# Bank layout of the last pair's value accumulation, and its normalise-and-project tail

A Trainium2 kernel in Tile, reviewed for correctness before it was run.

## The reference

~~~python
import numpy as np
import jax
import jax.numpy as jnp
def _softmax(x, axis=-1):
    return jax.nn.softmax(x, axis=axis)
def _gelu(x):
    return jax.nn.gelu(x, approximate=True)
def _silu(x):
    return jax.nn.silu(x)
def _sigmoid(x):
    return jax.nn.sigmoid(x)
def _layernorm(x, axis=-1, eps=1e-5):
    m = jnp.mean(x, axis=axis, keepdims=True)
    v = jnp.var(x, axis=axis, keepdims=True)
    return (x - m) / jnp.sqrt(v + eps)
def _scatter_add(tgt, idx, src, axis=0):
    return tgt.at[idx].add(src)
def _segment_sum(src, seg, n):
    return jax.ops.segment_sum(src, seg, n)
kernel_name = 'mk_conv_seq_d2_conv_nhwc96_6575f0'
def setup_inputs(seed: int = 0):
    np.random.seed(seed)
    _w = jnp.asarray
    def _rec_inputs():
        import jax
        import jax.numpy as jnp
        _gk = jax.random.key(seed)
        x = -0.0001732 + 1 * jax.random.normal(jax.random.fold_in(_gk, 1), (4, 128, 96, 96), jnp.float32)
        return x
    x = _rec_inputs()
    def _L0_conv_setup():
        import jax, jax.numpy as jnp
        import numpy as np
        B, C, CI, H, W = (4, 128, 64, 96, 96)
        SS = 2
        BN_EPS = 1e-05
        def conv1x1(x, w, b):
            return jnp.einsum('bchw,oc->bohw', x, w) + b[None, :, None, None]
        def maxpool2(x):
            b, c, h, w = x.shape
            return x.reshape(b, c, h // 2, 2, w // 2, 2).max(axis=(3, 5))
        key = jax.random.key(seed)
        ks = jax.random.split(key, 12)
        s_in = 1.0 / np.sqrt(C)
        s_ci = 1.0 / np.sqrt(CI)
        return {'x': jax.random.normal(ks[0], (B, C, H, W), jnp.float32), 'g_w': jax.random.normal(ks[1], (CI, C), jnp.float32) * s_in, 'g_b': jax.random.normal(ks[2], (CI,), jnp.float32) * 0.01, 'theta_w': jax.random.normal(ks[3], (CI, C), jnp.float32) * s_in, 'theta_b': jax.random.normal(ks[4], (CI,), jnp.float32) * 0.01, 'phi_w': jax.random.normal(ks[5], (CI, C), jnp.float32) * s_in, 'phi_b': jax.random.normal(ks[6], (CI,), jnp.float32) * 0.01, 'W_w': jax.random.normal(ks[7], (C, CI), jnp.float32) * s_ci, 'W_b': jax.random.normal(ks[8], (C,), jnp.float32) * 0.01, 'bn_gamma': jax.random.normal(ks[9], (C,), jnp.float32) * 0.1 + 1.0, 'bn_beta': jax.random.normal(ks[10], (C,), jnp.float32) * 0.1, 'bn_mean': jax.random.normal(ks[11], (C,), jnp.float32) * 0.1, 'bn_var': jax.random.uniform(jax.random.fold_in(key, 99), (C,), jnp.float32, 0.5, 1.5)}
    _L0_conv_all = _L0_conv_setup()
    _L0_conv_in = {k: v for k, v in _L0_conv_all.items() if k in ('g_w', 'g_b', 'theta_w', 'theta_b', 'phi_w', 'phi_b', 'W_w', 'W_b', 'bn_gamma', 'bn_beta', 'bn_mean', 'bn_var', )}
    del _L0_conv_all
    def _L1_conv_setup():
        import jax, jax.numpy as jnp
        import numpy as np
        B, C, CI, H, W = (4, 128, 64, 96, 96)
        SS = 2
        BN_EPS = 1e-05
        def conv1x1(x, w, b):
            return jnp.einsum('bchw,oc->bohw', x, w) + b[None, :, None, None]
        def maxpool2(x):
            b, c, h, w = x.shape
            return x.reshape(b, c, h // 2, 2, w // 2, 2).max(axis=(3, 5))
        key = jax.random.key(seed)
        ks = jax.random.split(key, 12)
        s_in = 1.0 / np.sqrt(C)
        s_ci = 1.0 / np.sqrt(CI)
        return {'x': jax.random.normal(ks[0], (B, C, H, W), jnp.float32), 'g_w': jax.random.normal(ks[1], (CI, C), jnp.float32) * s_in, 'g_b': jax.random.normal(ks[2], (CI,), jnp.float32) * 0.01, 'theta_w': jax.random.normal(ks[3], (CI, C), jnp.float32) * s_in, 'theta_b': jax.random.normal(ks[4], (CI,), jnp.float32) * 0.01, 'phi_w': jax.random.normal(ks[5], (CI, C), jnp.float32) * s_in, 'phi_b': jax.random.normal(ks[6], (CI,), jnp.float32) * 0.01, 'W_w': jax.random.normal(ks[7], (C, CI), jnp.float32) * s_ci, 'W_b': jax.random.normal(ks[8], (C,), jnp.float32) * 0.01, 'bn_gamma': jax.random.normal(ks[9], (C,), jnp.float32) * 0.1 + 1.0, 'bn_beta': jax.random.normal(ks[10], (C,), jnp.float32) * 0.1, 'bn_mean': jax.random.normal(ks[11], (C,), jnp.float32) * 0.1, 'bn_var': jax.random.uniform(jax.random.fold_in(key, 99), (C,), jnp.float32, 0.5, 1.5)}
    _L1_conv_all = _L1_conv_setup()
    _L1_conv_in = {k: v for k, v in _L1_conv_all.items() if k in ('g_w', 'g_b', 'theta_w', 'theta_b', 'phi_w', 'phi_b', 'W_w', 'W_b', 'bn_gamma', 'bn_beta', 'bn_mean', 'bn_var', )}
    del _L1_conv_all
    return {
        "x": x,
        "L0_conv_g_w": _L0_conv_in["g_w"],
        "L0_conv_g_b": _L0_conv_in["g_b"],
        "L0_conv_theta_w": _L0_conv_in["theta_w"],
        "L0_conv_theta_b": _L0_conv_in["theta_b"],
        "L0_conv_phi_w": _L0_conv_in["phi_w"],
        "L0_conv_phi_b": _L0_conv_in["phi_b"],
        "L0_conv_W_w": _L0_conv_in["W_w"],
        "L0_conv_W_b": _L0_conv_in["W_b"],
        "L0_conv_bn_gamma": _L0_conv_in["bn_gamma"],
        "L0_conv_bn_beta": _L0_conv_in["bn_beta"],
        "L0_conv_bn_mean": _L0_conv_in["bn_mean"],
        "L0_conv_bn_var": _L0_conv_in["bn_var"],
        "L1_conv_g_w": _L1_conv_in["g_w"],
        "L1_conv_g_b": _L1_conv_in["g_b"],
        "L1_conv_theta_w": _L1_conv_in["theta_w"],
        "L1_conv_theta_b": _L1_conv_in["theta_b"],
        "L1_conv_phi_w": _L1_conv_in["phi_w"],
        "L1_conv_phi_b": _L1_conv_in["phi_b"],
        "L1_conv_W_w": _L1_conv_in["W_w"],
        "L1_conv_W_b": _L1_conv_in["W_b"],
        "L1_conv_bn_gamma": _L1_conv_in["bn_gamma"],
        "L1_conv_bn_beta": _L1_conv_in["bn_beta"],
        "L1_conv_bn_mean": _L1_conv_in["bn_mean"],
        "L1_conv_bn_var": _L1_conv_in["bn_var"],
    }
def reference(x, L0_conv_g_w, L0_conv_g_b, L0_conv_theta_w, L0_conv_theta_b, L0_conv_phi_w, L0_conv_phi_b, L0_conv_W_w, L0_conv_W_b, L0_conv_bn_gamma, L0_conv_bn_beta, L0_conv_bn_mean, L0_conv_bn_var, L1_conv_g_w, L1_conv_g_b, L1_conv_theta_w, L1_conv_theta_b, L1_conv_phi_w, L1_conv_phi_b, L1_conv_W_w, L1_conv_W_b, L1_conv_bn_gamma, L1_conv_bn_beta, L1_conv_bn_mean, L1_conv_bn_var):
    import jax
    import jax.numpy as jnp
    def _L0_conv_ref(x, g_w, g_b, theta_w, theta_b, phi_w, phi_b, W_w, W_b, bn_gamma, bn_beta, bn_mean, bn_var):
        import jax, jax.numpy as jnp
        import numpy as np
        B, C, CI, H, W = (4, 128, 64, 96, 96)
        SS = 2
        BN_EPS = 1e-05
        def conv1x1(x, w, b):
            return jnp.einsum('bchw,oc->bohw', x, w) + b[None, :, None, None]
        def maxpool2(x):
            b, c, h, w = x.shape
            return x.reshape(b, c, h // 2, 2, w // 2, 2).max(axis=(3, 5))
        b = x.shape[0]
        g_x = maxpool2(conv1x1(x, g_w, g_b)).reshape(b, CI, -1).transpose(0, 2, 1)
        theta_x = conv1x1(x, theta_w, theta_b).reshape(b, CI, -1).transpose(0, 2, 1)
        phi_x = maxpool2(conv1x1(x, phi_w, phi_b)).reshape(b, CI, -1)
        f = jnp.einsum('bqc,bck->bqk', theta_x, phi_x)
        attn = jax.nn.softmax(f, axis=-1)
        y = jnp.einsum('bqk,bkc->bqc', attn, g_x)
        y = y.transpose(0, 2, 1).reshape(b, CI, H, W)
        W_y = conv1x1(y, W_w, W_b)
        inv = bn_gamma * jax.lax.rsqrt(bn_var + BN_EPS)
        W_y = W_y * inv[None, :, None, None] + (bn_beta - bn_mean * inv)[None, :, None, None]
        return W_y + x
    def _L1_conv_ref(x, g_w, g_b, theta_w, theta_b, phi_w, phi_b, W_w, W_b, bn_gamma, bn_beta, bn_mean, bn_var):
        import jax, jax.numpy as jnp
        import numpy as np
        B, C, CI, H, W = (4, 128, 64, 96, 96)
        SS = 2
        BN_EPS = 1e-05
        def conv1x1(x, w, b):
            return jnp.einsum('bchw,oc->bohw', x, w) + b[None, :, None, None]
        def maxpool2(x):
            b, c, h, w = x.shape
            return x.reshape(b, c, h // 2, 2, w // 2, 2).max(axis=(3, 5))
        b = x.shape[0]
        g_x = maxpool2(conv1x1(x, g_w, g_b)).reshape(b, CI, -1).transpose(0, 2, 1)
        theta_x = conv1x1(x, theta_w, theta_b).reshape(b, CI, -1).transpose(0, 2, 1)
        phi_x = maxpool2(conv1x1(x, phi_w, phi_b)).reshape(b, CI, -1)
        f = jnp.einsum('bqc,bck->bqk', theta_x, phi_x)
        attn = jax.nn.softmax(f, axis=-1)
        y = jnp.einsum('bqk,bkc->bqc', attn, g_x)
        y = y.transpose(0, 2, 1).reshape(b, CI, H, W)
        W_y = conv1x1(y, W_w, W_b)
        inv = bn_gamma * jax.lax.rsqrt(bn_var + BN_EPS)
        W_y = W_y * inv[None, :, None, None] + (bn_beta - bn_mean * inv)[None, :, None, None]
        return W_y + x
    def _gn(v, G=32, eps=1e-5):
        B_, H_, W_, C_ = v.shape
        g = v.reshape(B_, H_, W_, G, C_ // G)
        m = jnp.mean(g, axis=(1, 2, 4), keepdims=True)
        s = jnp.var(g, axis=(1, 2, 4), keepdims=True)
        return ((g - m) / jnp.sqrt(s + eps)).reshape(v.shape)
    def _ln_c(v, eps=1e-6):
        m = jnp.mean(v, axis=-1, keepdims=True)
        s = jnp.var(v, axis=-1, keepdims=True)
        return (v - m) / jnp.sqrt(s + eps)
    def _ln_t(v, eps=1e-5):
        m = jnp.mean(v, axis=-1, keepdims=True)
        s = jnp.var(v, axis=-1, keepdims=True)
        return (v - m) / jnp.sqrt(s + eps)
    def _to_tokens(v):
        B_, H_, W_, C_ = v.shape
        return v.reshape(B_, H_ * W_, C_)
    def _from_tokens(t, like):
        return t.reshape(like.shape)
    x = _L0_conv_ref(x, L0_conv_g_w, L0_conv_g_b, L0_conv_theta_w, L0_conv_theta_b, L0_conv_phi_w, L0_conv_phi_b, L0_conv_W_w, L0_conv_W_b, L0_conv_bn_gamma, L0_conv_bn_beta, L0_conv_bn_mean, L0_conv_bn_var)
    x = _L1_conv_ref(x, L1_conv_g_w, L1_conv_g_b, L1_conv_theta_w, L1_conv_theta_b, L1_conv_phi_w, L1_conv_phi_b, L1_conv_W_w, L1_conv_W_b, L1_conv_bn_gamma, L1_conv_bn_beta, L1_conv_bn_mean, L1_conv_bn_var)
    return x
~~~

## The kernel before

This version passed the check below.

Parts that the change does not touch are left out, as marked.

~~~python
from contextlib import ExitStack
import concourse.bass as bass
import concourse.tile as tile
from concourse import mybir
from concourse.bass import ts
from concourse.masks import make_identity
from concourse._compat import with_exitstack
F32 = mybir.dt.float32
I32 = mybir.dt.int32
AF = mybir.ActivationFunctionType
ALU = mybir.AluOpType
AX = mybir.AxisListType
PSUM = bass.MemoryType.PSUM
P = 128
B, C, CI, H, W = 4, 128, 64, 96, 96
HW = H * W
NK = (H // 2) * (W // 2)
QT = 512
NQ = HW // QT
KT = 128
NKT = NK // KT
GT = 6
CC = 4 * W
MC = 384
NMC = NK // MC
BN_EPS = 1e-5
PARAMS = ["g_w", "g_b", "theta_w", "theta_b", "phi_w", "phi_b", "W_w", "W_b",
          "bn_gamma", "bn_beta", "bn_mean", "bn_var"]
PT = 2 * QT
NP = HW // PT
KB = 2
NB = NKT // KB
FIRST = 7
NU = 4
UB = 3
UN = 4 * W
UK = UN // 4
TB = NKT // 2
STEPS = (8, 9, 11, 12, 14, 17, 20, 23)
THETAS = 6
ALONE = (1, 10)
LOADS = (4, 12)
STORE = 3
DRAIN = 15
MIX = 22
FOLDS = (8, 9, 11, 12, 15), (17, 18, 20, 21, 24)
HALVES = (11, 1)
SOON = 8
NORM, PROJECT = (1, 11), (3, 13)
PREPARE = (1, 4, 10)
SQ = 32
EXPS = 5
WARM = (5, 3)
EXTRA = 6
CYCLE = 2 * NB
ORDER = ((0, 0), (1, 0), (0, 1), (2, 0), (1, 1), (3, 0), (2, 1), (3, 1))
SHIFT = 35.0
SUM_MIN, SUM_MAX = 1e-20, 1e30
NEWTON, NEWTON_LOW = 14, 2.0**-20
NEWTONS = (16, 18, 22, 25, 34, 36, 43, 52, 54, 58, 61, 70, 72, 79, 82, 88, 90, 94)
RESIDUAL, GROWTH = 4e-12, 16384.0
@with_exitstack
def shifted_blocks(ctx: ExitStack, tc: tile.TileContext, x: bass.AP, layers, out: bass.AP, flag):
    nc = tc.nc
    const = ctx.enter_context(tc.tile_pool(name="const", bufs=1))
    prep = ctx.enter_context(tc.tile_pool(name="prep", bufs=1))
    xp = ctx.enter_context(tc.tile_pool(name="xp", bufs=3))
    kvp = ctx.enter_context(tc.tile_pool(name="kvp", bufs=2))
    work = ctx.enter_context(tc.tile_pool(name="work", bufs=2))
    rowp = ctx.enter_context(
        tc.tile_pool(name="rowp", bufs=2, space=bass.MemoryType.DRAM)
    )
    ps_sc = ctx.enter_context(tc.tile_pool(name="ps_sc", bufs=2, space=PSUM))
    ps_av = ctx.enter_context(tc.tile_pool(name="ps_av", bufs=1, space=PSUM))
    ps_misc = ctx.enter_context(tc.tile_pool(name="ps_misc", bufs=2, space=PSUM))
# ... lines 76 to 78 left out
    ident = const.tile([P, P], F32, name="ident")
    make_identity(nc, ident)
    eps = const.tile([P, 1], F32, name="eps")
    nc.vector.memset(eps, BN_EPS)
    nshift = const.tile([P, 1], F32, name="nshift")
    nc.vector.memset(nshift, -SHIFT)
    ones = const.tile([P, CI], F32, name="ones")
    nc.vector.memset(ones, 1.0)
    extra = len(ORDER) * NP + 1
    notes = const.tile([P, extra + 2, 2], F32, name="notes")
    nc.vector.memset(notes, 0.0)
    square_rows = const.tile([SQ, P], F32, name="square_rows")
    stage = const.tile([P, NK], F32, name="stage")
    pooled = const.tile([P, UB * UK], F32, name="pooled")
    pooled_g = const.tile([P, 2, UB * UK], F32, name="pooled_g")
    sums = [const.tile([P, 2, UN], F32, name=f"sums_{i}") for i in range(2)]
    parts = const.tile([P, SQ], F32, name="parts")
    nc.vector.memset(parts, 1.0)
    limits = const.tile([P, 2], F32, name="limits")
    for i, limit in enumerate((SUM_MAX, 1.0 / SUM_MIN)):
        nc.vector.memset(limits[:, i : i + 1], limit)
    def new_x(b):
        return xp.tile([C, HW], F32, tag="x", name=f"x_{b}")
# ... lines 102 to 115 left out
    def transposed(src, rows, cols, name, ps=None):
        if ps is None:
            ps = ps_misc.tile([P, QT], F32, tag="misc", name=f"{name}_ps")
        nc.tensor.transpose(ps[:cols, :rows], src, ident[:rows, :rows])
        t = const.tile([cols, rows], F32, name=name)
# ... lines 121 to 128 left out
    class Layer:
        def __init__(self, l, p):
            self.l, self.p, self.col = l, p, {}
        def load_gphi(self, engines):
            self.gphi_nat = prep.tile([2 * CI, C], F32, tag="gphi_nat", name=f"gphi_nat_{self.l}")
            for i, key in enumerate(("g", "phi")):
                engines[i].dma_start(out=self.gphi_nat[ts(i, CI), :], in_=self.p[f"{key}_w"])
        def load_theta(self, engine):
            self.theta_nat = prep.tile([CI, C], F32, tag="theta_nat", name=f"theta_nat_{self.l}")
# ... lines 138 to 143 left out
        def make_std(self):
            self.std = prep.tile([C, 1], F32, name=f"std_{self.l}")
# ... lines 146 to 148 left out
        def make_scale(self):
            self.W_bn = slice_of(CI)
            self.inv = prep.tile([C, 1], F32, name=f"inv_{self.l}")
# ... lines 152 to 154 left out
        def steps_gphi(self):
            self.gphi = const.tile([C, 2 * CI], F32, name=f"gphiT_{self.l}")
            return turned(self.gphi, self.gphi_nat)
        def steps_mixed(self):
            low, high = slice(0, CI), slice(CI, P)
            g, phi = slice(0, CI), slice(CI, 2 * CI)
            m = self.mixed = const.tile([P, 7, CI], F32, name=f"mixed_{self.l}")
# ... lines 162 to 180 left out
            def crossed_again():
                nc.scalar.copy(m[high, 6, :], m[low, 6, :])
                nc.scalar.copy(m[low, 0, :], m[high, 0, :])
            def last():
                add(m[high, 6, :], m[high, 6, :], w[high, phi])
            return [crossed, lower, upper, crossed_again, last]
        def steps_theta(self):
            self.theta = const.tile([C, CI], F32, name=f"thetaT_{self.l}")
            return turned(self.theta, self.theta_nat)
        def steps_W(self):
            W = self.W = const.tile([2 * CI, C], F32, name=f"WT_{self.l}")
            both = lambda: nc.scalar.copy(W[CI:, :], W[:CI, :])
            return [self.make_scale] + turned_later(W[:CI, :], self) + [both, self.make_shift]
        def make_shift(self):
            nc.vector.tensor_mul(self.g_b, self.g_b, self.W_bn)
            through = prep.tile([C, 1], F32, name=f"through_{self.l}")
            nc.vector.tensor_reduce(through, self.g_b, AX.X, ALU.add)
            shift = const.tile([C, 1], F32, name=f"shift_{self.l}")
# ... lines 199 to 204 left out
        def split_shift(self):
            self.upper, self.lower = (
                const.tile([C, 1], F32, name=f"shift_{self.l}_{i}") for i in range(2)
# ... lines 208 to 211 left out
    def turned_later(dst, layer):
        made = []
        def step(n):
            if not made:
                made.extend(turned(dst, layer.W_bn))
            made[n]()
        return [lambda n=n: step(n) for n in range(2)]
    class Fold:
        def __init__(self):
# ... lines 221 to 227 left out
            for l, w in enumerate(ws):
                w.B = const.tile([P, CI], F32, name=f"BT_{l}")
# ... lines 230 to 235 left out
        def squares(self, l):
            A = ws[l].W_bn[:CI, :]
# ... lines 238 to 340 left out
    def columns(wanted, name, engine, rows=None):
        if rows is None:
            rows = prep.tile([SQ, C], F32, name=f"rows_{name}")
# ... lines 344 to 350 left out
        def make():
            cols = const.tile([C, SQ], F32, name=f"cols_{name}")
# ... lines 353 to 357 left out
    def two_banks(name):
        return [ps_misc.tile([P, QT], F32, tag="misc", name=f"{name}_{i}") for i in range(2)]
# ... lines 360 to 366 left out
    class Block:
        def __init__(self, xt, w, store, name):
            self.xt, self.w, self.store, self.name = xt, w, store, name
            self.whole, self.gphi = False, stage
        def begin_keys(self):
            name = self.name
            self.phi = kvp.tile([P, NK], F32, tag="phi", name=f"phi_{name}")
            self.gT = kvp.tile([P, NKT, CI], F32, tag="gT", name=f"gT_{name}")
            self.centre = kvp.tile([P, 1], F32, tag="centre", name=f"centre_{name}")
            if not self.whole:
                self.thetas = rowp.tile([P, HW // 2], F32, tag="thetas", name=f"thetas_{name}")
# ... lines 378 to 407 left out
        def banks(self, j):
            name = f"gphi_ps_{self.name}_{j}"
            if j == FIRST - 1:
                ps = ps_av.tile([P, PT], F32, tag="av", name=name)
            elif j % 2 == 0:
                return two_banks(name)
            else:
                ps = ps_sc.tile([P, PT], F32, tag="sc", name=name)
# ... lines 416 to 421 left out
        def pooled_first(self):
            pss = self.banks(0) + self.banks(1)
            self.products(0, pss[0])
            self.products(2, pss[2], lower=False)
            self.pool(0, pss[0])
            self.products(1, pss[1])
            self.pool(1, pss[1])
            self.products(2, pss[2], upper=False)
            self.products(3, pss[3])
            return pss[2:]
# ... lines 432 to 661 left out
    class Pair:
        def __init__(self, blk, p, number):
            self.blk, self.p, self.number = blk, p, number
            self.name = f"{blk.name}_{p}"
            self.es = {}
            self.last = number == len(ORDER) * NP - 1
            self.folded = not blk.whole and number < late
        def weights(self, h, c):
            rows = ts(h, CI)
            if self.blk.whole:
                return self.blk.w.W[rows, ts(c, CI)]
            return self.blk.w.B[rows, :] if c else ident[rows, rows]
        def runs(self, full):
            if self.blk.whole:
                return full[:, ts(self.p, PT)].rearrange("p (r n) -> p r n", r=2)
            return full.rearrange("p (r n) -> p r n", r=2)[:, :, ts(self.p, QT)]
        def theta(self, ps):
            for h in range(2):
                nc.tensor.matmul(
                    ps[ts(h, CI), :], lhsT=self.blk.w.theta,
                    rhs=self.runs(self.blk.xt)[:, h, :], start=True, stop=True,
                )
        def load_theta(self):
            self.th = work.tile([P, QT], F32, tag="theta", name=f"theta_{self.name}", bufs=2)
            nc.sync.dma_start(out=self.th, in_=self.blk.thetas[:, ts(self.p, QT)])
        def theta_alone(self):
            pss = two_banks(f"theta_ps_{self.name}")
            def make():
                for c in range(2):
                    for r in range(2):
                        nc.tensor.matmul(
                            pss[r][ts(c, CI), :], lhsT=self.blk.w.theta[ts(r, CI), :],
                            rhs=self.runs(self.blk.xt)[ts(r, CI), c, :],
                            start=True, stop=True,
                        )
            def take():
                self.take_theta(pss[0])
                nc.vector.tensor_add(self.th, self.th, pss[1])
            return make, take
        def take_theta(self, ps):
            if self.number == 2:
                self.th = slice_of(QT)
            else:
                self.th = work.tile([P, QT], F32, tag="theta", name=f"theta_{self.name}", bufs=2)
            nc.scalar.activation(self.th, ps, AF.Identity, bias=self.blk.w.col["theta_b"])
        def scores(self, k, rowwise=False):
            ps = ps_sc.tile([P, PT], F32, tag="sc", name=f"sc_{self.name}_{k}")
            for i in range(4):
                h, c = divmod(i, 2) if rowwise else (i % 2, i // 2)
                nc.tensor.matmul(
                    ps[ts(c, CI), ts(h, QT)], lhsT=self.blk.keys_of(k, c, h),
                    rhs=self.th[ts(h, CI), :], start=True, stop=True,
                )
            if self.last and k >= NKT - EXTRA:
                if k == NKT - EXTRA:
                    self.extra = new_x("exps")
                e = self.extra[:, ts(k - NKT + EXTRA, PT)]
            else:
                e = work.tile([P, PT], F32, tag="exp", name=f"exp_{self.name}_{k}", bufs=EXPS)
            nc.scalar.activation(e, ps, AF.Exp, bias=nshift)
            self.es[k] = e
        def add_up(self, k):
            e = self.es[k]
            if k == 1:
                self.sum = work.tile([P, PT], F32, tag="sum", name=f"sum_{self.name}")
                nc.vector.tensor_add(self.sum, self.es[0], e)
            elif k > 1 and not (self.last and k == NKT - 1):
                nc.vector.tensor_add(self.sum, self.sum, e)
        def values(self, k):
            if k == 0:
                self.av = ps_av.tile([P, PT], F32, tag="av", name=f"av_{self.name}")
            e = self.es[k]
            for h in range(2):
                for r in range(2):
                    nc.tensor.matmul(
                        self.av[ts(h, CI), ts(r, QT)], lhsT=self.blk.gT[ts(r, CI), k, :],
                        rhs=e[ts(r, CI), ts(h, QT)],
                        start=(k == 0), stop=(k == NKT - 1),
                    )
            if k == NKT - 1 and not self.last:
                self.halves = work.tile([P, PT], F32, tag="halves", name=f"halves_{self.name}")
                nc.scalar.copy(self.halves, self.av)
        def half_values(self, k, i):
            n, e = QT // 2, self.es[k]
            for h in range(2):
                for r in range(2):
                    nc.tensor.matmul(
                        self.av[ts(h, CI), r * QT + i * n : r * QT + (i + 1) * n],
                        lhsT=self.blk.gT[ts(r, CI), k, :],
                        rhs=e[ts(r, CI), h * QT + i * n : h * QT + (i + 1) * n],
                        start=False, stop=(k == NKT - 1 and i == 1),
                    )
        def last_denominators(self):
            n = QT // 2
            self.rc = self.sum[:, :QT]
            own, other = self.rc[:, :n], self.rc[:, n:]
            den = ps_sc.tile([P, PT], F32, tag="sc", name="den_last_ps")[:, :n]
            for part in (self.sum, self.es[NKT - 1]):
                for i in range(2):
                    for h in range(2):
                        nc.tensor.matmul(
                            den[ts(2 * h + i, SQ), :], lhsT=ones[:, :SQ],
                            rhs=part[:, ts(h, QT)].rearrange(
                                "p (k q n) -> p q k n", q=2, n=P
                            )[:, i],
                            start=part is self.sum, stop=part is not self.sum,
                        )
            for k in range(n // P):
                nc.vector.reciprocal(own[:, ts(k, P)], den[:, ts(k, P)])
            nc.vector.tensor_reduce(notes[:, self.number, :1], den, AX.X, ALU.add)
            for k in range(n // P):
                cols = ts(k, P)
                nc.scalar.activation(
                    other[:, cols], own[:, cols], AF.Identity,
                    accum_out=notes[:, self.number + k, 1:],
                )
                for h in range(2):
                    even, odd = (slice(q * SQ, (q + 1) * SQ) for q in (2 * h, 2 * h + 1))
                    nc.scalar.copy(other[even, cols], own[odd, cols])
                    nc.gpsimd.tensor_copy(own[odd, cols], own[even, cols])
        def folds(self):
            low, high, n = slice(0, CI), slice(CI, P), QT // 2
            quads = [(i, i ^ 1, i % 2) for i in range(P // SQ)]
            folded = lambda: self.sum[:, :n]
            def cross():
                self.turned = work.tile(
                    [P, QT], F32, tag="turned", name=f"turned_{self.name}", bufs=1
                )
                nc.sync.dma_start(out=self.turned[low], in_=self.sum[high, :QT])
                nc.sync.dma_start(out=self.turned[high], in_=self.sum[low, QT:])
            def add():
                for h in range(2):
                    nc.gpsimd.dma_start(
                        out=self.turned[ts(h, CI)], in_=self.sum[ts(h, CI), ts(h, QT)],
                        accum_op=ALU.add,
                    )
            def cross_again():
                for i, j, k in quads:
                    nc.sync.dma_start(
                        out=folded()[ts(i, SQ)], in_=self.turned[ts(j, SQ), ts(k, n)]
                    )
            def add_again():
                for i, j, k in quads:
                    nc.gpsimd.dma_start(
                        out=folded()[ts(i, SQ)], in_=self.turned[ts(i, SQ), ts(k, n)],
                        accum_op=ALU.add,
                    )
            def turn():
                turned, m = self.turned[:, :n], n // SQ
                nc.vector.transpose(turned, folded())
                nc.vector.tensor_reduce(
                    parts[:, :m], turned.rearrange("p (b k) -> p b k", k=SQ), AX.X, ALU.add
                )
                both = work.tile([P, 2, SQ], F32, tag="both", name=f"both_{self.name}", bufs=1)
# ... lines 816 to 819 left out
                row = rowp.tile([2, QT], F32, tag="row", name=f"row_{self.name}")
# ... lines 821 to 833 left out
        def turn(self, h):
            if h == 0:
                self.turned = work.tile(
# ... lines 837 to 843 left out
        def invert(self):
            four = square_rows.rearrange("p (k q) -> p k q", q=SQ)
            both = work.tile([P, 2, SQ], F32, tag="both", name=f"both_{self.name}", bufs=1)[:SQ]
# ... lines 847 to 883 left out
                for h in range(2):
                    nc.tensor.matmul(
                        self.pss[h][ts(c, CI), :], lhsT=self.weights(h, c),
                        rhs=self.y[ts(h, CI), :], start=True, stop=True,
                    )
        def add_top(self):
            here, top = self.runs(self.blk.xt), self.halves[:, QT:]
            nc.scalar.activation(top, self.y, AF.Identity, bias=self.blk.w.upper)
            for h in range(2):
                nc.gpsimd.dma_start(
                    out=here[:CI, h, :], in_=top[ts(h, CI), :], accum_op=ALU.add
                )
        def add(self):
            here = self.runs(self.blk.xt)
            w, n = self.blk.w, QT // 2
            if self.folded:
                for h in range(2):
                    nc.scalar.activation(
                        self.y[:, ts(h, n)], self.pss[h][:, :n], AF.Identity, bias=w.lower
                    )
                for c in range(2):
                    nc.gpsimd.dma_start(
                        out=here[CI:, :, ts(c, n)],
                        in_=self.y[ts(c, CI), :].rearrange("p (h n) -> p h n", h=2),
                        accum_op=ALU.add,
                    )
            elif self.number < late:
                for h in range(2):
                    nc.scalar.activation(
                        self.halves[:, ts(h, QT)], self.pss[h], AF.Identity,
                        bias=self.blk.w.shift,
                    )
                nc.gpsimd.dma_start(
                    out=here, in_=self.halves.rearrange("p (r n) -> p r n", r=2),
                    accum_op=ALU.add,
                )
            else:
                for h in range(2):
                    dst = here[:, h, :]
                    nc.vector.scalar_tensor_tensor(
                        dst, self.pss[h], self.blk.w.shift, dst, op0=ALU.add, op1=ALU.add
                    )
                self.put()
        def put(self):
            if self.blk.store is not None:
                nc.sync.dma_start(out=self.runs(self.blk.store), in_=self.runs(self.blk.xt))
        def finish(self, check, result):
            n = QT // 2
            y = work.tile([P, PT], F32, tag="halves", name=f"halves_{self.name}")
            rc = self.rc.rearrange("p (q k n) -> p k q n", q=2, n=P)
            pss = [
                ps_sc.tile([P, PT], F32, tag="sc", name=f"W_ps_{self.name}_{i}").rearrange(
                    "p (h n) -> p h n", h=2
                )[:, :, :n] for i in range(2)
            ]
            def part(full, i):
                return self.runs(full)[:, :, ts(i, n)]
            for i in range(2):
                for k in range(NKT - 4, NKT):
                    self.half_values(k, i)
            for i in range(2):
                for r in range(2):
                    here = [
                        t[:, r * QT + i * n : r * QT + (i + 1) * n].rearrange(
                            "p (q n) -> p q n", n=P
                        ) for t in (y, self.av)
                    ]
                    nc.vector.tensor_mul(*here, rc[:, i])
                if i == 0:
                    check()
            for i in range(2):
                for r in range(2):
                    for c in range(2):
                        for h in range(2):
                            nc.tensor.matmul(
                                pss[i][ts(c, CI), h, :], lhsT=self.weights(h, c),
                                rhs=y[ts(h, CI), r * QT + i * n : r * QT + (i + 1) * n],
                                start=r == 0, stop=r == 1,
                            )
            for i in range(2):
                here = part(self.blk.xt, i)
                nc.vector.scalar_tensor_tensor(
                    here, pss[i], self.blk.w.shift, here, op0=ALU.add, op1=ALU.add
                )
                nc.sync.dma_start(out=part(self.blk.store, i), in_=here)
            result()
    def thetas(both):
        pss = two_banks(f"theta_ps_{both[0].name}")
        def part(i, rows, c):
            pair = both[i]
            return (
                pss[i][ts(c, CI), :], pair.blk.w.theta[rows, :],
                pair.runs(pair.blk.xt[rows, :])[:, c, :],
            )
        def take():
            for i in range(2):
                both[i].take_theta(pss[i])
        return crosswise(part, take)
    ws = [Layer(l, p) for l, p in enumerate(layers)]
    ws[0].load_gphi((nc.scalar, nc.sync))
    xs = {0: load_x(0, 12)}
    ws[0].load_theta(nc.scalar)
    first_cols = columns(
        [(ws[0], "theta_b"), (ws[0], "bn_var"), (ws[1], "bn_var")], "first", nc.scalar,
        square_rows,
    )
    nc.scalar.preload_act_table(AF.Sqrt)
    rest = ("bn_gamma", "bn_beta", "bn_mean", "W_b")
    other_cols = columns(
        [(w, key) for w in ws for key in rest] + [(ws[1], "theta_b")], "other", nc.sync
    )
    ws[0].load_W(nc.sync)
    blocks = []
    for b, l in ORDER:
        store = out[b].rearrange("c h w -> c (h w)") if l else None
        blocks.append(Block(None, ws[l], store, f"{b}_{l}"))
    def set_x(n):
        blocks[n].xt = xs[ORDER[n][0]]
    def begin(n):
        blocks[n].begin_keys()
    late = len(blocks) * NP - 2
    blocks[0].whole = True
    pairs = [Pair(blk, p, n * NP + p) for n, blk in enumerate(blocks) for p in range(NP)]
    total = len(pairs) * NB
    warm = ps_av.tile([P, PT], F32, tag="av", name="warm_ps")
    def busy(n):
        for i in range(n):
            nc.tensor.matmul(warm[:, :P], lhsT=ident, rhs=ident, start=True, stop=True)
    set_x(0)
    begin(0)
    b0 = blocks[0]
    busy(WARM[0])
    ws[0].make_gphi()
    for step in ws[0].steps_theta():
        step()
    busy(WARM[1])
    second_batch = b0.pooled_first()
    b0.centring(KB)
    b0.batch(0)
    for j in range(1, FIRST):
# ... lines 1024 to 1029 left out
        if j == 1:
            th = ps_sc.tile([P, PT], F32, tag="sc", name="theta_ps_0")[:, :QT]
# ... lines 1032 to 1074 left out
    for n in range(1, len(blocks)):
# ... lines 1076 to 1078 left out
        for u in range(NU):
            unit, cycle = Unit(blocks[n], u), first + u * CYCLE
            units[n, u] = unit
            for i, t in enumerate(STEPS):
                assert cycle + t not in stages
                stages[cycle + t] = (unit, i)
            for i, step in unit.build() + unit.pools():
# ... lines 1086 to 1094 left out
    ends = {
        1: (1,), total - 3: (NKT - 8,), total - 2: (NKT - 7,), total - 1: (NKT - 6,), total: (),
    }
    def is_free(t):
        q, s = 2 * (t // CYCLE), t % CYCLE
        return not (
            t in stages or t in mixes or t in keys or t - 1 in keys or t in (THETAS, THETAS + 1)
            or (0 < q < NP - 1 and s in ALONE) or (q and s in PROJECT)
        )
    firsts, closes = {15: fold.scale}, {15: fold.init}
    todo = [None] + fold.steps() + [fold.together]
    for t in NEWTONS:
        assert is_free(t) and t not in firsts
        firsts[t], closes[t] = todo.pop(0), todo.pop(0)
    assert not todo and t < (NP + 2) * NB + 3
    then(t + 2, fold.note)
    then(t + 3, fold.note_growth)
    gone, pending = [], (None, None)
    for t in range(total + 1):
# ... lines 1114 to 1119 left out
        unit, stage_of = stages.get(t, (None, None))
        assert unit is None or (t not in keys and second is None)
        if t in keys:
            n, i = keys[t]
# ... lines 1124 to 1129 left out
        elif t == THETAS:
            first, *pending = thetas(pairs[1:3])
        elif 0 < q < NP - 1 and s in ALONE:
            second, take = pairs[q + 1 + ALONE.index(s)].theta_alone()
        elif t == total - 1:
            second, take = even.multiply, even.add
        elif gone and s in PROJECT:
            pair = gone[PROJECT.index(s)]
            second, take = pair.multiply, pair.add
            later(t + STORE, pair.put)
        if t in firsts:
            assert first is None and second is None
            fold.begin(t)
            first = firsts[t]
        if t < total:
            now, j = divmod(t, NB)
            if s == 0 and q:
                gone = pairs[q - 2 : q]
            if s == 0 and q < late:
                for pair, at in zip((even, odd), FOLDS):
                    for i, step in zip(at, pair.folds()):
                        later(t + i, step)
            for i, at in enumerate(LOADS):
                if s == at and NP - 1 <= q < len(pairs) - 1 - i:
                    pairs[q + 1 + i].load_theta()
            if q == late and s == DRAIN:
                nc.gpsimd.drain()
            if t in loads:
# ... lines 1158 to 1161 left out
        for i in range(KB):
            if t < total:
                pairs[now].scores(j * KB + i, rowwise=stage_of == 0 and i == 1)
            if i == 0 and first:
                first()
        if second:
            second()
        for i in range(KB):
            if t < total:
                pairs[now].add_up(j * KB + i)
            if i == (stage_of == 0) and take:
                take()
        if t < 2:
            b0.batch(FIRST - 2 + t)
        if t - 2 in keys and t < NB:
            b0.batch(keys[t - 2][1])
        if t:
# ... lines 1179 to 1181 left out
        if t < total:
            for i, pair in enumerate(gone):
                if s == NORM[i]:
                    pair.normalise()
                if s == NORM[i] + 1 and pair.folded:
                    pair.add_top()
            for i, pair in enumerate((even, gone[1] if gone else None)):
                if pair is None:
                    continue
                sooner = q == late and i == 0
                if sooner and s in (SOON, SOON + 1):
                    pair.turn(s - SOON)
                if s == (SOON + 2 if sooner else HALVES[i]):
                    pair.add_halves()
                if sooner and s == SOON + 2:
                    pair.invert()
            if q == late and s == 14:
                even.normalise()
        if closes.get(t):
            closes[t]()
        if t == total - 1:
            odd.half_values(NKT - 5, 0)
            odd.last_denominators()
            odd.half_values(NKT - 5, 1)
        for i, k in squares.get(t, []):
            b0.square(i, k)
        for step in tails.pop(t, []):
            step()
        for step in after.pop(t, []):
            step()
    assert not after and not tails
    good = const.tile([P, 2], F32, name="good")
    def check():
# ... lines 1215 to 1225 left out
def general_blocks(ctx: ExitStack, tc: tile.TileContext, x: bass.AP, layers, out: bass.AP):
    nc = tc.nc
    const = ctx.enter_context(tc.tile_pool(name="const", bufs=1))
    prep = ctx.enter_context(tc.tile_pool(name="prep", bufs=2))
    xp = ctx.enter_context(tc.tile_pool(name="xp", bufs=2))
    yp = ctx.enter_context(tc.tile_pool(name="yp", bufs=1))
    kvp = ctx.enter_context(tc.tile_pool(name="kvp", bufs=2))
    work = ctx.enter_context(tc.tile_pool(name="work", bufs=3))
    ps_max = ctx.enter_context(tc.tile_pool(name="ps_max", bufs=3, space=PSUM))
    ps_sc = ctx.enter_context(tc.tile_pool(name="ps_sc", bufs=2, space=PSUM))
    ps_av = ctx.enter_context(tc.tile_pool(name="ps_av", bufs=2, space=PSUM))
    ps_misc = ctx.enter_context(tc.tile_pool(name="ps_misc", bufs=1, space=PSUM))
    ident = const.tile([P, P], F32, name="ident")
    make_identity(nc, ident)
    eps = const.tile([P, 1], F32, name="eps")
    nc.vector.memset(eps, BN_EPS)
    def load_x(b):
        xt = xp.tile([C, HW], F32, tag="x", name=f"x_{b}")
# ... lines 1244 to 1250 left out
    def column(src, name):
        t = const.tile([src.shape[0], 1], F32, name=name)
        nc.gpsimd.dma_start(out=t, in_=as_column(src))
        return t
    def transposed(src, rows, cols, name):
        ps = ps_misc.tile([P, QT], F32, tag="misc", name=f"{name}_ps")
        nc.tensor.transpose(ps[:cols, :rows], src, ident[:rows, :rows])
        t = const.tile([cols, rows], F32, name=name)
        nc.vector.tensor_copy(t, ps[:cols, :rows])
        return t
    def load_layer(l, p):
        w = {}
        for name, pair in (("theta", ("theta", "theta")), ("gphi", ("g", "phi"))):
            nat = prep.tile([2 * CI, C], F32, tag="wnat", name=f"{name}_nat_{l}")
            bias = const.tile([2 * CI, 1], F32, name=f"{name}_b_{l}")
# ... lines 1266 to 1275 left out
        std = const.tile([C, 1], F32, name=f"std_{l}")
        nc.scalar.activation(std, var, AF.Sqrt, bias=eps)
        inv = const.tile([C, 1], F32, name=f"inv_{l}")
        nc.vector.reciprocal(inv, std)
        nc.vector.tensor_mul(inv, inv, gamma)
        shift = const.tile([C, 1], F32, name=f"shift_{l}")
# ... lines 1282 to 1284 left out
        W_nat = prep.tile([C, CI], F32, tag="Wnat", name=f"W_nat_{l}")
        nc.gpsimd.dma_start(out=W_nat, in_=p["W_w"])
        W_bn = prep.tile([C, CI], F32, tag="Wbn", name=f"W_bn_{l}")
# ... lines 1288 to 1290 left out
    def keys_and_values(xt, w, name):
        gphi = kvp.tile([P, NK], F32, tag="gphi", name=f"gphi_{name}")
        phi1 = kvp.tile([CI + 1, NK], F32, tag="phi1", name=f"phi1_{name}")
        gT = kvp.tile([P, NKT, 2 * CI], F32, tag="gT", name=f"gT_{name}")
        nc.gpsimd.memset(phi1[CI:, :], 1.0)
        nc.gpsimd.memset(gT[:, :, CI:], 1.0)
        def pooled(r):
            ps = ps_sc.tile([P, QT], F32, tag="sc", name=f"gphi_ps_{name}_{r}")
# ... lines 1299 to 1301 left out
            full = work.tile([P, CC], F32, tag="full", name=f"full_{name}_{r}")
            nc.scalar.activation(full, ps[:, :CC], AF.Identity, bias=w["gphi_b"])
            half = work.tile([P, CC // 2], F32, tag="half", name=f"half_{name}_{r}")
# ... lines 1305 to 1312 left out
        def spread(i):
            keys = ts(i, GT * KT)
            nc.scalar.copy(phi1[:CI, keys], gphi[CI:, keys])
            ps = ps_max.tile([P, QT], F32, tag="mx", name=f"gT_ps_{name}_{i}")
# ... lines 1317 to 1325 left out
        for r in range(HW // CC):
            pooled(r)
            if r % per == 0 and r:
                spread(r // per - 1)
        spread(NKT // GT - 1)
        return gphi, phi1, gT
    def stage1(xt, w, phis, name):
        th = work.tile([P, QT], F32, tag="theta", name=f"theta_{name}")
        mx = work.tile([P, QT // P, NMC], F32, tag="mxs", name=f"mx_{name}")
        nm = work.tile([P, QT // P], F32, tag="nm", name=f"nm_{name}")
        def theta():
            ps = ps_misc.tile([P, QT], F32, tag="misc", name=f"theta_ps_{name}")
            nc.tensor.matmul(ps, lhsT=w["theta"], rhs=xt, start=True, stop=True)
            nc.scalar.activation(th, ps, AF.Identity, bias=w["theta_b"])
        def pair(a, c):
            pss = []
            for h in range(2):
                ps = ps_max.tile([P, QT], F32, tag="mx", name=f"max_ps_{name}_{a}_{c + h}")
# ... lines 1344 to 1357 left out
        def row():
            ps = ps_misc.tile([P, QT], F32, tag="misc", name=f"m_ps_{name}")
# ... lines 1360 to 1371 left out
    def finish(av, xt, w, dst, store, name):
        rc = work.tile([CI, QT], F32, tag="rc", name=f"rc_{name}")
        y = work.tile([CI, QT], F32, tag="y", name=f"y_{name}")
        def recip(i):
            nc.vector.reciprocal(rc[:, ts(i, P)], av[CI:, ts(i, P)])
        def norm():
            nc.vector.tensor_mul(y, av[:CI, :], rc)
        def project():
            ps = ps_misc.tile([P, QT], F32, tag="misc", name=f"W_ps_{name}")
# ... lines 1381 to 1383 left out
            )
            if store is not None:
                nc.gpsimd.dma_start(out=store, in_=dst)
        steps = {i: (lambda i=i: recip(i)) for i in range(QT // P)}
# ... lines 1388 to 1393 left out
    def stage2(th, phi1, gT, hooks, name):
        av = ps_av.tile([P, QT], F32, tag="av", name=f"av_{name}")
        es = {}
        def scores(k):
            ps = ps_sc.tile([P, QT], F32, tag="sc", name=f"sc_{name}_{k}")
# ... lines 1399 to 1401 left out
            e = work.tile([P, QT], F32, tag="exp", name=f"exp_{name}_{k}", bufs=4)
            nc.scalar.activation(e, ps, AF.Exp)
            es[k] = e
        scores(0)
        for k in range(NKT):
            if k + 1 < NKT:
                scores(k + 1)
            for steps in hooks:
                if k in steps:
                    steps[k]()
            nc.tensor.matmul(
                av, lhsT=gT[:, k, :], rhs=es.pop(k), start=(k == 0), stop=(k == NKT - 1)
            )
        return av
    def block(xt, w, yt, store, name):
        gphi, phi1, gT = keys_and_values(xt, w, name)
# ... lines 1418 to 1421 left out
        for i in range(NQ):
# ... lines 1423 to 1425 left out
            if i + 1 < NQ:
                nxt, steps = stage1(xt[:, ts(i + 1, QT)], w, phis, f"{name}_{i + 1}")
                hooks.append(steps)
            av = stage2(th, phi1, gT, hooks, tag)
            if yt is not None:
                dst, to = yt[:, ts(i, QT)], None
            else:
                dst = work.tile([C, QT], F32, tag="out", name=f"out_{tag}")
                to = store[:, ts(i, QT)]
            ending = finish(av, xt[:, ts(i, QT)], w, dst, to, tag)
            th = nxt
        run(ending)
    xt = load_x(0)
    ws = [load_layer(l, p) for l, p in enumerate(layers)]
    for b in range(B):
        nxt = load_x(b + 1) if b + 1 < B else None
        yt = yp.tile([C, HW], F32, tag="y1", name=f"y1_{b}")
# ... lines 1443 to 1445 left out
def nonlocal_blocks(tc: tile.TileContext, x: bass.AP, layers, out: bass.AP):
    with tc.tile_pool(name="flag", bufs=1) as pool:
        flag = pool.tile([1, 1], I32, name="flag")
# ... lines 1449 to 1452 left out
_INS = ["x"] + [f"L{l}_conv_{p}" for l in range(2) for p in PARAMS]
_OUTS = [((B, C, H, W), "float32")]
def kernel(**inputs):
# ... lines 1456 to 1459 left out
    from concourse.bass_utils import run_bass_kernel_spmd as _run
    nc = _bacc.Bacc("TRN2", target_bir_lowering=False, num_devices=1)
    arrays, args = {}, {}
    for name in _INS:
        a = _np.ascontiguousarray(inputs[name])
        arrays[f"in_{name}_dram"] = a
        args[name] = nc.dram_tensor(f"in_{name}_dram", a.shape, _mybir.dt.from_np(a.dtype), kind="ExternalInput").ap()
    outs = []
    for i, (shape, dtype) in enumerate(_OUTS):
        dt = _mybir.dt.from_np(_np.dtype(dtype))
        outs.append(nc.dram_tensor(f"out_{i}_dram", shape, dt, kind="ExternalOutput").ap())
# ... lines 1471 to 1477 left out
~~~

## The change

The last pair's value accumulator is laid out so that each half of the query columns fills one PSUM bank, instead of both halves being spread across two banks. All of its key tiles now go through `half_values`, which allocates `av` at the first key tile and marks start and stop per key tile. The reads in `finish` and the projection operands use the same new column order. This lets the tail normalise half 0 while TensorE is still completing half 1 in the other bank.

~~~diff
--- before.py
+++ after.py
@@ -727,8 +727,12 @@
                 nc.vector.tensor_add(self.sum, self.es[0], e)
             elif k > 1 and not (self.last and k == NKT - 1):
                 nc.vector.tensor_add(self.sum, self.sum, e)
         def values(self, k):
+            if self.last:
+                for i in range(2):
+                    self.half_values(k, i)
+                return
             if k == 0:
                 self.av = ps_av.tile([P, PT], F32, tag="av", name=f"av_{self.name}")
             e = self.es[k]
             for h in range(2):
@@ -737,20 +741,22 @@
                         self.av[ts(h, CI), ts(r, QT)], lhsT=self.blk.gT[ts(r, CI), k, :],
                         rhs=e[ts(r, CI), ts(h, QT)],
                         start=(k == 0), stop=(k == NKT - 1),
                     )
-            if k == NKT - 1 and not self.last:
+            if k == NKT - 1:
                 self.halves = work.tile([P, PT], F32, tag="halves", name=f"halves_{self.name}")
                 nc.scalar.copy(self.halves, self.av)
         def half_values(self, k, i):
             n, e = QT // 2, self.es[k]
+            if k == 0 and i == 0:
+                self.av = ps_av.tile([P, PT], F32, tag="av", name=f"av_{self.name}")
             for h in range(2):
                 for r in range(2):
                     nc.tensor.matmul(
-                        self.av[ts(h, CI), r * QT + i * n : r * QT + (i + 1) * n],
+                        self.av[ts(h, CI), i * QT + r * n : i * QT + (r + 1) * n],
                         lhsT=self.blk.gT[ts(r, CI), k, :],
                         rhs=e[ts(r, CI), h * QT + i * n : h * QT + (i + 1) * n],
-                        start=False, stop=(k == NKT - 1 and i == 1),
+                        start=(k == 0), stop=(k == NKT - 1),
                     )
         def last_denominators(self):
             n = QT // 2
             self.rc = self.sum[:, :QT]
@@ -943,9 +949,9 @@
                     self.half_values(k, i)
             for i in range(2):
                 for r in range(2):
                     here = [
-                        t[:, r * QT + i * n : r * QT + (i + 1) * n].rearrange(
+                        t[:, i * QT + r * n : i * QT + (r + 1) * n].rearrange(
                             "p (q n) -> p q n", n=P
                         ) for t in (y, self.av)
                     ]
                     nc.vector.tensor_mul(*here, rc[:, i])
@@ -956,9 +962,9 @@
                     for c in range(2):
                         for h in range(2):
                             nc.tensor.matmul(
                                 pss[i][ts(c, CI), h, :], lhsT=self.weights(h, c),
-                                rhs=y[ts(h, CI), r * QT + i * n : r * QT + (i + 1) * n],
+                                rhs=y[ts(h, CI), i * QT + r * n : i * QT + (r + 1) * n],
                                 start=r == 0, stop=r == 1,
                             )
             for i in range(2):
                 here = part(self.blk.xt, i)
~~~

## The check

The check is the build for the chip, then a run in the instruction-level simulator with its race detector on. The run must end, and the outputs must be finite and agree with the reference within bounds. The ways it can end:

A. it passes
B. a data race: two accesses to the same memory (SBUF, PSUM or DRAM) that nothing orders, a PSUM bank conflict among them
C. a semaphore race: a wait that different increments can meet, or an increment or clear that is not ordered with a wait and can change what the wait sees
D. deadlock or hang: instructions wait on each other for ever, whether the build finds the cycle, the simulator stops, or the run times out
E. NaN or inf turns up in an output or on the way
F. wrong values: finite, but they differ from the reference by more than the check allows
G. a read of memory that was never written or still holds another tile's data, or an access out of bounds
H. the build refuses the kernel: no space, an operand or instruction that the hardware rules do not allow, or a check of the builder such as low-precision accumulation
I. the chip stops the program with an error

## The review, before the run

**Tile life of `av`.** The last pair no longer allocates in `values`. `half_values` allocates when `k == 0 and i == 0`, and `values(0)` calls i = 0 first. The tag, pool and shape are unchanged: [128, 1024] fp32, two banks. The scheduled calls still reach every key tile. With NKT = 18, `ends` gives 10, 11 and 12, the trip at `total - 1` gives NKT - 5 = 13, and `finish` gives 14 to 17. No slot is added and no cycle appears.

**Layout of the readers.** The matmuls write `i * QT + r * n`. The multiply in `finish` reads the same slice of `av` and writes the same slice of `y`, and the projection reads that slice of `y`. `rc[:, i]` still matches the [128, 2, 128] view of query half i. The exp operand `h * QT + i * n` is unchanged. The slices cover 0..1023 with no gap, so nothing unwritten is read.

**Ordering.** VectorE reads of `av` follow TensorE writes through Tile's dependencies. Each half now sits in its own bank, so half-0 reads and half-1 writes no longer share one. The `halves` copy in `values` cannot run for the last pair because of the early return. No semaphore is written by hand.

**Accumulation flags.** This is the doubtful place. In the old layout, `values` gave each r its own bank (`ts(r, QT)`) and each h its own two quadrants. Every `start=(k == 0)` therefore had a private bank and quadrants. The old `half_values` only added, with `start=False`.

In the new layout, r = 0 occupies columns 0..255 and r = 1 columns 256..511 of the same bank i, on the same 64 partitions `ts(h, CI)`. Both matmuls carry `start=(k == 0)`. The Trainium skill's PSUM page says a start matmul clears the written-bits of the whole 2 KiB bank on the quadrants it touches, leaving the data, and then sets bits only for the columns it writes.

Trace for i = 0, h = 0:

- k = 0, r = 0, start: bank 0, quadrants 0 and 1 are cleared; columns 0..255 are written and their bits set.
- k = 0, r = 1, start: the same region is cleared again; columns 256..511 are written and set. Columns 0..255 keep their data but their bits are now clear.
- k = 1, r = 0, no start: bits clear, so it overwrites. The k = 0 product is lost.
- k = 1, r = 1: bits set, so it adds. From k = 2 on, both add.

The same happens for h = 1 in quadrants 2 and 3, and for i = 1 in the other bank. TensorE runs in program order and the loop is h, then r, so no schedule rescues it. Elsewhere the kernel avoids this pattern: `finish` takes `[:, :, :n]` of a two-bank tile so that each h has its own bank while r accumulates.

**Size of the error.** The first 64 of 2304 keys vanish from the numerator for all 1024 queries of the last pair. The denominator comes from `self.sum` and `es` and still counts them. The average lost weight is about 64/2304 = 2.8%. The scores have a spread of several units, so the softmax is peaked. Where a dominant key lies in that group, y loses most of its value and the output moves by order one. The visible denominator code uses `sum` and `es`, not `av`, so those notes would not expose the loss. An elementwise bound should catch it; only a loose global norm could hide it, since one of 36 output pairs is affected.

**NaN and bounds.** The lost term is replaced by a finite product, so no NaN arises. All slices lie inside their tiles. A group check that refuses a second start in an open bank is possible but less likely than plain wrong sums.

The place that deserves the least trust is `start=(k == 0)` in `half_values` together with the column slice `i * QT + r * n`.

Chances: A 7%, B 3%, C 1%, D 2%, E 1%, F 78%, G 2%, H 4%, I 2%.

Forecast: F

## The result

The version failed with a data race.

~~~text
PsumBankConflict: PSUM bank conflict (core 0): PE WRITE(av_3_1_8_22309) and the earlier PE WRITE(av_3_1_8_22309) both use PSUM bank 4, partitions 0-31, and nothing orders them: the earlier instruction is PE instruction #11653 and engine PE is only synchronized with PE instructions through #11644. PSUM collision: two Tensor Engine matmuls from different row tiles (stationary operands at SBUF partitions 0 and 64, tiling mode 64x64) write the same PSUM bank quadrant (partitions 0-63 and 0-63) without ordering. The PE array runs different row tiles of one tiling mode concurrently; on trn2 this is NRT error 1004 (PSUM_COLLISION) at 4 or more fp32 columns per matmul and silently wrong sums at 1-2 columns. Order the two with a semaphore wait, or put them on different banks. (neuron-cc's scheduler fences such pairs, in a pass concourse does not run; Tile serializes the accesses to each PSUM bank.)
Prior Instruction I-22310 :  PE Matmult wait:S[Activation_49]>=1919 out=[dt.float32@av_3_1_8_22309_set:[[1024, 64], [1, 256]]] in=[dt.float32@exp_3_1_8_0_22270_set:[[1024, 64], [1, 256]], dt.float32@gT_3_1_17790_set:[[1152, 64], [1, 64]]] start_tensor_calc=True stop_tensor_calc=False tile_size=(64, 64) tile_position=(0, 0) 
Current Instruction I-22311 :  PE Matmult out=[dt.float32@av_3_1_8_22309_set+256:[[1024, 64], [1, 256]]] in=[dt.float32@exp_3_1_8_0_22270_set+65536:[[1024, 64], [1, 256]], dt.float32@gT_3_1_17790_set+73728:[[1152, 64], [1, 64]]] start_tensor_calc=True stop_tensor_calc=False tile_size=(64, 64) tile_position=(64, 0) 
~~~

## The repair

A later version passed the same check. Against the failing version:

~~~diff
--- before.py
+++ after.py
@@ -722,46 +722,45 @@
             self.es[k] = e
         def add_up(self, k):
             e = self.es[k]
             if k == 1:
                 self.sum = work.tile([P, PT], F32, tag="sum", name=f"sum_{self.name}")
                 nc.vector.tensor_add(self.sum, self.es[0], e)
             elif k > 1 and not (self.last and k == NKT - 1):
                 nc.vector.tensor_add(self.sum, self.sum, e)
         def values(self, k):
-            if self.last:
-                for i in range(2):
-                    self.half_values(k, i)
-                return
             if k == 0:
                 self.av = ps_av.tile([P, PT], F32, tag="av", name=f"av_{self.name}")
             e = self.es[k]
             for h in range(2):
                 for r in range(2):
                     nc.tensor.matmul(
                         self.av[ts(h, CI), ts(r, QT)], lhsT=self.blk.gT[ts(r, CI), k, :],
                         rhs=e[ts(r, CI), ts(h, QT)],
                         start=(k == 0), stop=(k == NKT - 1),
                     )
-            if k == NKT - 1:
+            if k == NKT - 1 and not self.last:
                 self.halves = work.tile([P, PT], F32, tag="halves", name=f"halves_{self.name}")
                 nc.scalar.copy(self.halves, self.av)
         def half_values(self, k, i):
             n, e = QT // 2, self.es[k]
-            if k == 0 and i == 0:
-                self.av = ps_av.tile([P, PT], F32, tag="av", name=f"av_{self.name}")
+            late = i == 1 and k >= NKT - 4
+            if late and k == NKT - 4:
+                self.rest = two_banks(f"rest_{self.name}")
             for h in range(2):
                 for r in range(2):
+                    own = self.av[:, r * QT + i * n : r * QT + (i + 1) * n]
                     nc.tensor.matmul(
-                        self.av[ts(h, CI), i * QT + r * n : i * QT + (r + 1) * n],
+                        (self.rest[r][:, :n] if late else own)[ts(h, CI), :],
                         lhsT=self.blk.gT[ts(r, CI), k, :],
                         rhs=e[ts(r, CI), h * QT + i * n : h * QT + (i + 1) * n],
-                        start=(k == 0), stop=(k == NKT - 1),
+                        start=late and k == NKT - 4,
+                        stop=k == NKT - 1,
                     )
         def last_denominators(self):
             n = QT // 2
             self.rc = self.sum[:, :QT]
             own, other = self.rc[:, :n], self.rc[:, n:]
             den = ps_sc.tile([P, PT], F32, tag="sc", name="den_last_ps")[:, :n]
             for part in (self.sum, self.es[NKT - 1]):
                 for i in range(2):
                     for h in range(2):
@@ -930,49 +929,58 @@
                         dst, self.pss[h], self.blk.w.shift, dst, op0=ALU.add, op1=ALU.add
                     )
                 self.put()
         def put(self):
             if self.blk.store is not None:
                 nc.sync.dma_start(out=self.runs(self.blk.store), in_=self.runs(self.blk.xt))
         def finish(self, check, result):
             n = QT // 2
             y = work.tile([P, PT], F32, tag="halves", name=f"halves_{self.name}")
+            end = work.tile([P, QT], F32, tag="theta", name=f"end_{self.name}", bufs=2)
             rc = self.rc.rearrange("p (q k n) -> p k q n", q=2, n=P)
             pss = [
                 ps_sc.tile([P, PT], F32, tag="sc", name=f"W_ps_{self.name}_{i}").rearrange(
                     "p (h n) -> p h n", h=2
                 )[:, :, :n] for i in range(2)
             ]
             def part(full, i):
                 return self.runs(full)[:, :, ts(i, n)]
-            for i in range(2):
-                for k in range(NKT - 4, NKT):
-                    self.half_values(k, i)
-            for i in range(2):
+            def scale(i, sources, to):
                 for r in range(2):
                     here = [
-                        t[:, i * QT + r * n : i * QT + (r + 1) * n].rearrange(
-                            "p (q n) -> p q n", n=P
-                        ) for t in (y, self.av)
+                        t.rearrange("p (q n) -> p q n", n=P)
+                        for t in (to[:, r * n : (r + 1) * n], sources[r])
                     ]
                     nc.vector.tensor_mul(*here, rc[:, i])
-                if i == 0:
-                    check()
-            for i in range(2):
-                for r in range(2):
+            def products(i, y, rs, start, stop):
+                for r in rs:
                     for c in range(2):
                         for h in range(2):
                             nc.tensor.matmul(
                                 pss[i][ts(c, CI), h, :], lhsT=self.weights(h, c),
-                                rhs=y[ts(h, CI), i * QT + r * n : i * QT + (r + 1) * n],
-                                start=r == 0, stop=r == 1,
+                                rhs=y[ts(h, CI), r * n : (r + 1) * n],
+                                start=start and r == 0, stop=stop and r == 1,
                             )
-            for i in range(2):
+            both = range(2)
+            own = [[self.av[:, r * QT + i * n : r * QT + (i + 1) * n] for r in both] for i in both]
+            for k in range(NKT - 4, NKT):
+                self.half_values(k, 0)
+            for i in both:
+                scale(i, own[i], y[:, ts(i, QT)])
+            check()
+            for k in range(NKT - 4, NKT - 1):
+                self.half_values(k, 1)
+            products(0, y[:, :QT], both, True, True)
+            self.half_values(NKT - 1, 1)
+            products(1, y[:, QT:], both, True, False)
+            scale(1, [t[:, :n] for t in self.rest], end)
+            products(1, end, both, False, True)
+            for i in both:
                 here = part(self.blk.xt, i)
                 nc.vector.scalar_tensor_tensor(
                     here, pss[i], self.blk.w.shift, here, op0=ALU.add, op1=ALU.add
                 )
                 nc.sync.dma_start(out=part(self.blk.store, i), in_=here)
             result()
     def thetas(both):
         pss = two_banks(f"theta_ps_{both[0].name}")
         def part(i, rows, c):
~~~

## Which parts matter

Each of these was run through the same check:

- only the part of the repair at lines 731 to 734 (from `if self.last:`) of the failing version: failed with a data race, as before
- only the part of the repair at lines 745 to 745 (from `if k == NKT - 1:`) of the failing version: failed with a data race, as before
- only the part of the repair at lines 939 to 939 (from `rc = self.rc.rearrange("p (q k n) -> p k q n", q=2, n=P)`) of the failing version: failed with a data race, as before
- only the part of the repair at lines 947 to 961 (from `for i in range(2):`) of the failing version: was refused by the build ("  line 1472, in kernel: with _tile.TileContext(nc) as tc:")
- the repair without its part at lines 745 to 745 (from `if k == NKT - 1:`) of the failing version: passed the check
- the repair without its part at lines 966 to 969 (from `rhs=y[ts(h, CI), i * QT + r * n : i * QT + (r + 1) * n],`) of the failing version: was refused by the build ("  line 1472, in kernel: with _tile.TileContext(nc) as tc:")

## Why

The fault is the new column slice in `half_values`: `self.av[ts(h, CI), i * QT + r * n : i * QT + (r + 1) * n]`. The index `r` selects more than output columns. It also selects which 64 partitions the operands come from: `lhsT=self.blk.gT[ts(r, CI), k, :]` and `rhs=e[ts(r, CI), ...]`. So r = 0 and r = 1 use different row tiles of the PE array.

An fp32 row of `av` is 1024 columns, which is two banks of 512. With `QT` = 512 and `n` = 256, the first call, `half_values(0, 0)`, counts out as follows:

- h = 0, r = 0: columns 0..255, partitions 0..63, operands at partition 0.
- h = 0, r = 1: columns 256..511, partitions 0..63, operands at partition 64.

These are the two printed instructions. The outputs are at `av` and `av+256`. The second one's inputs are at +65536 = 64 × 1024 in the exp tile and +73728 = 64 × 1152 in `gT`. The tile positions are (0, 0) and (64, 0). Both outputs lie in bank 4 and both cover its first two quadrants.

The second matmul carries no wait, and the message says PE is synchronized only through #11644 while the earlier write is #11653. Issue order is therefore the only relation between them. Different row tiles run concurrently, so issue order does not separate their writes. Columns being disjoint does not help either, because the conflict is per bank and quadrant.

The version that passed used `r * QT + i * n`. There r = 1 started at column 512, in the other bank, so each row tile had its own bank. The two h values may share a bank because for one r they use the same row tile and write different quadrants.

The repair restores that rule. `own` is again `r * QT + i * n`. The late products of half 1 go to `self.rest[r]`, one bank per r from `two_banks`. Deleting the `if self.last:` branch sends the early key tiles back through `values`, whose `ts(r, QT)` also gives one bank per r. This cures the fault; it does not merely quiet the checker.

The runs of parts fit:

- Deleting the `if self.last:` branch alone still raced. By reading, `values` then starts each r in its own bank, and `half_values` runs only later key tiles, where `start=(k == 0)` is false. The slice alone is enough to collide. Which pair that run reported is not shown.
- The `and not self.last` condition has nothing to do with the fault. Alone it still raced, and the repair without it passed.
- The `end` tile alone left the race in place.
- The rewritten `finish` loops alone, and the repair without the changed tail of the projection, were refused by the build. Only a traceback line is printed, so the reason is not settled.

The `half_values` hunk was not run by itself. `rest`, `end`, `scale` and `products` are not needed against the race, since the version before, without them, passed. They let half 1 go on in banks of its own while half 0 is scaled. Restoring the old slices, starts, stops and `values` is the smaller repair, and that version's pass is the evidence for it.

A second fault sits on the same lines. With `start=(k == 0)` on both r in one bank, the second start would clear the first's written-bits. The run stopped at its first conflict, so its effect on the values is not shown. Ordering the two matmuls without moving them (not run) would leave that fault in place.

## On a chip

Yes: the Trainium skill's PSUM page reports, from measurement, that two TensorE writes from different row tiles of one tiling mode into one bank and quadrant raise error 1004 at four or more fp32 columns, and each matmul here writes 256. The tool message says the same. By the same page the shared start would also lose the first r = 0 product silently.

## The review in hindsight

The review stopped at the right lines and the right pair of matmuls, but for a different mechanism, and chose F. It wrote that r = 0 and r = 1 share bank i "on the same 64 partitions `ts(h, CI)`", then followed only the written-bits. The step that fell short is "TensorE runs in program order and the loop is h, then r, so no schedule rescues it." Matmuls are issued in program order, but that order was taken to keep the two writes apart, without checking which rows of the array each matmul uses.

The code shows it. `gT[ts(r, CI), k, :]` and `e[ts(r, CI), ...]` start at partition 0 for r = 0 and at partition 64 for r = 1, so these are two row tiles. The ordering paragraph considered TensorE against the engines that read `av`, not one TensorE write against another, and the review gave B 3%.

The review also noticed that `finish` gives each h its own bank in `pss`, and read it only as protection for the start flags. There `rhs=y[ts(h, CI), ...]` makes h the row tile, so the same layout also keeps row tiles in separate banks.

The lost-product argument agrees with the rule for start flags, but the run ended before any value was compared.

## What to carry to other kernels

When a matmul uses fewer than 128 contraction rows, note the start partition of its stationary and moving operands: a different start is a different row tile, and matmuls of different row tiles can run concurrently. Unless a wait or an explicit drain orders their writes, check that different row tiles of one tiling mode write different PSUM banks or different quadrants; disjoint columns of one bank and quadrant are not enough. When a change re-packs PSUM columns, list bank, quadrants, row tile and start flag for every matmul of one trip, and check for collisions and for starts that clear a neighbour's bits as two separate questions.
